# A change to a kernel

A Trainium2 kernel in raw Bass. Each change is traced through the code before it is run; then its result is given, and at the end why.

## The reference

~~~python
import numpy as np
import jax
import jax.numpy as jnp
def _softmax(x, axis=-1):
    return jax.nn.softmax(x, axis=axis)
def _gelu(x):
    return jax.nn.gelu(x, approximate=True)
def _silu(x):
    return jax.nn.silu(x)
def _sigmoid(x):
    return jax.nn.sigmoid(x)
def _layernorm(x, axis=-1, eps=1e-05):
    m = jnp.mean(x, axis=axis, keepdims=True)
    v = jnp.var(x, axis=axis, keepdims=True)
    return (x - m) / jnp.sqrt(v + eps)
def _scatter_add(tgt, idx, src, axis=0):
    return tgt.at[idx].add(src)
def _segment_sum(src, seg, n):
    return jax.ops.segment_sum(src, seg, n)
kernel_name = 'mk_adj_resnorm_d1_adj_r2_853fbe'
def setup_inputs(seed: int=0):
    np.random.seed(seed)
    _w = jnp.asarray
    def _rec_inputs():
        import jax
        import jax.numpy as jnp
        _gk = jax.random.key(seed)
        x = -0.000929 + 1 * jax.random.normal(jax.random.fold_in(_gk, 1), (8192, 64), jnp.float32)
        _a = jax.random.bernoulli(jax.random.fold_in(_gk, 2), 0.00195312, (8192, 8192))
        _a = jnp.logical_or(_a, jnp.swapaxes(_a, -1, -2))
        _a = jnp.logical_or(_a, jnp.eye(8192, dtype=bool))
        _af = _a.astype(jnp.float32)
        _af = _af * jax.random.uniform(jax.random.fold_in(_gk, 3), (8192, 8192), jnp.float32, 0.05, 1)
        adj = _af
        return (x, adj)
    x, adj = _rec_inputs()
    def _L0_gnn_setup():
        import jax, jax.numpy as jnp
        import numpy as np
        P_DROP = 0.1
        key = jax.random.key(seed)
        k1, k2, k3 = jax.random.split(key, 3)
        N, D = (8192, 64)
        x = jax.random.normal(k1, (N, D), dtype=jnp.float32)
        adj = jax.random.uniform(k2, (N, N), dtype=jnp.float32)
        u = jax.random.uniform(k3, (N, D), dtype=jnp.float32)
        return {'x': x, 'adj': adj, 'u': u}
    _L0_gnn_all = _L0_gnn_setup()
    _L0_gnn_in = {k: v for k, v in _L0_gnn_all.items() if k in ('u',)}
    del _L0_gnn_all
    return {'x': x, 'adj': adj, 'L0_gnn_u': _L0_gnn_in['u']}
def reference(x, adj, L0_gnn_u):
    import jax
    import jax.numpy as jnp
    def _L0_gnn_ref(x, adj, u):
        import jax, jax.numpy as jnp
        import numpy as np
        P_DROP = 0.1
        keep = (u >= P_DROP).astype(x.dtype)
        x_drop = x * keep / (1.0 - P_DROP)
        return jnp.matmul(adj, x_drop)
    x = _layernorm(x + _L0_gnn_ref(x, adj, L0_gnn_u), axis=-1)
    return x
_drawn_inputs = setup_inputs
def setup_inputs(seed=0):
    import zlib
    import numpy as np
    out = dict(_drawn_inputs(seed))
    spreads = {}
    factors = {}
    for name, (base, spread) in spreads.items():
        noise = np.random.default_rng([zlib.crc32(name.encode()), seed]).standard_normal(out[name].shape)
        drawn = base * np.exp(spread * noise) if base else spread * noise
        out[name] = jnp.asarray(drawn.astype(out[name].dtype))
    for name, factor in factors.items():
        out[name] = (out[name] * factor).astype(out[name].dtype)
    return out
~~~

## The kernel

This version passes the check below.

~~~python
from contextlib import ExitStack
import concourse.bass as bass
from concourse import mybir
P = 128
N = 8192
D = 64
CHUNKS = N // P
BANK = 512
HALVES = 2
BLOCK = HALVES * BANK
BLOCKS = N // BLOCK
CHUNKS_PER_BLOCK = BLOCK // P
CHUNKS_PER_HALF = CHUNKS_PER_BLOCK // HALVES
K_PER_PIECE = 2
K_PER_HALF_PIECE = 4
PIECE = K_PER_PIECE * BLOCK
PIECES = CHUNKS // K_PER_PIECE
LAST = BLOCKS * PIECES
SLOTS = 8
SPLITS = 4
GROUPS = PIECES // SLOTS
FINE_PIECES = 4
PARTS = 4
PART = PIECE // PARTS
DMA = 16
P_DROP = 0.1
EPS = 1e-5
def dropout_matmul_layernorm(nc, x, u, adj, out):
    fp32 = mybir.dt.float32
    fp32r = mybir.dt.float32r
    ALU = mybir.AluOpType
    x_dram = x.rearrange("(p c) d -> p (c d)", p=P)
    u_dram = u.rearrange("(p c) d -> p (c d)", p=P)
    out_dram = out.rearrange("(p c) d -> p (c d)", p=P)
    with ExitStack() as ctx:
        def sbuf(name, shape, dt=fp32):
            return ctx.enter_context(nc.sbuf_tensor(name, shape, dt))
        def psum(name, shape):
            return ctx.enter_context(nc.psum_tensor(name, shape, fp32))
        def semaphore(name):
            return ctx.enter_context(nc.semaphore(name))
        x_sb = sbuf("x_sb", [P, CHUNKS, D])
        dropped = sbuf("dropped", [P, CHUNKS, D])
        weights = sbuf("weights", [P, CHUNKS, 2 * D], fp32r)
        raw = sbuf("raw", [P, SLOTS, PIECE])
        high = sbuf("high", [P, SPLITS, PIECE], fp32r)
        low = sbuf("low", [P, SPLITS, PIECE], fp32r)
        join = sbuf("join", [P, D])
        sums = sbuf("sums", [P, BLOCK])
        rows = sbuf("rows", [P, CHUNKS_PER_BLOCK, D])
        stats = sbuf("stats", [P, CHUNKS_PER_BLOCK, 6])
        mean = sbuf("mean", [P, CHUNKS_PER_BLOCK])
        apart = sbuf("apart", [P, CHUNKS_PER_BLOCK])
        squares = sbuf("squares", [P, CHUNKS_PER_BLOCK])
        between = sbuf("between", [P, CHUNKS_PER_BLOCK])
        var_eps = sbuf("var_eps", [P, CHUNKS_PER_BLOCK])
        minus_half = sbuf("minus_half", [P, CHUNKS_PER_BLOCK])
        rstd = sbuf("rstd", [P, CHUNKS_PER_BLOCK])
        centred = sbuf("centred", [P, CHUNKS_PER_BLOCK, D])
        normed = sbuf("normed", [P, CHUNKS_PER_BLOCK, D])
        acc = psum("acc", [P, BLOCK])
        turned = psum("turned", [P, CHUNKS_PER_BLOCK, D])
        x_loaded = semaphore("x_loaded")
        u_loaded = semaphore("u_loaded")
        raw_loaded = [semaphore(f"raw_loaded{s}") for s in range(SLOTS)]
        part_loaded = [semaphore(f"part_loaded{f}") for f in range(FINE_PIECES * PARTS)]
        drop_scaled = semaphore("drop_scaled")
        x_dropped = semaphore("x_dropped")
        weights_high = semaphore("weights_high")
        weights_ready = semaphore("weights_ready")
        minus_half_ready = semaphore("minus_half_ready")
        join_zeroed = semaphore("join_zeroed")
        join_half = semaphore("join_half")
        join_ready = semaphore("join_ready")
        high_ready = semaphore("high_ready")
        low_ready = semaphore("low_ready")
        multiplied = semaphore("multiplied")
        sums_ready = semaphore("sums_ready")
        unit_turned = semaphore("unit_turned")
        rows_ready = semaphore("rows_ready")
        stats_ready = semaphore("stats_ready")
        parities_joined = semaphore("parities_joined")
        moments_ready = semaphore("moments_ready")
        var_ready = semaphore("var_ready")
        rstd_ready = semaphore("rstd_ready")
        centred_ready = semaphore("centred_ready")
        normed_ready = semaphore("normed_ready")
        out_stored = semaphore("out_stored")
        last_centred = semaphore("last_centred")
        last_normed = semaphore("last_normed")
        last_stored = semaphore("last_stored")
        block = ctx.enter_context(nc.Block())
        whole = slice(0, CHUNKS_PER_BLOCK)
        half = [slice(h * CHUNKS_PER_HALF, (h + 1) * CHUNKS_PER_HALF) for h in range(HALVES)]
        FIRST_FINE = LAST - FINE_PIECES
        parts = [(FIRST_FINE + f // PARTS, slice(f % PARTS * PART, (f % PARTS + 1) * PART))
                 for f in range(FINE_PIECES * PARTS)]
        def spread(values, c):
            return values[:, c].unsqueeze(2).broadcast_to([P, c.stop - c.start, D])
        @block.sync
        def _(sp):
            sp.dma_start(dropped[:, :, :], u_dram).then_inc(u_loaded, DMA)
            sp.dma_start(x_sb[:, :, :], x_dram).then_inc(x_loaded, DMA)
            for s in range(SLOTS):
                sp.dma_start(raw[:, s, :], adj[s]).then_inc(raw_loaded[s], DMA)
            def load(g, s):
                sp.wait_ge(low_ready, (g - 1) * SLOTS + s + 1)
                sp.dma_start(raw[:, s, :], adj[g * SLOTS + s]).then_inc(raw_loaded[s], DMA)
            with sp.Fori(1, BLOCKS * GROUPS - 1) as g:
                for s in range(SLOTS):
                    load(g, s)
            for s in range(SLOTS - FINE_PIECES):
                load(BLOCKS * GROUPS - 1, s)
            for f, (piece, part) in enumerate(parts):
                sp.wait_ge(low_ready, piece - SLOTS + 1)
                sp.dma_start(raw[:, piece % SLOTS, part], adj[piece][:, part]).then_inc(part_loaded[f], DMA)
            sp.wait_ge(last_normed, 1)
            start = (CHUNKS - CHUNKS_PER_HALF) * D
            sp.dma_start(out_dram[:, start:], normed[:, half[1], :]).then_inc(last_stored, DMA)
            sp.wait_ge(last_stored, DMA)
        @block.gpsimd
        def _(pool):
            nc.gpsimd.memset(minus_half[:, :], -0.5).then_inc(minus_half_ready, 1)
            nc.gpsimd.memset(join[:, :], 0.0).then_inc(join_zeroed, 1)
            pool.wait_ge(join_zeroed, 1)
            nc.gpsimd.affine_select(out=join[:, :], in_=join[:, :], compare_op=ALU.not_equal, fill=1.0,
                                    base=0, pattern=[[-1, D]], channel_multiplier=1).then_inc(join_half, 1)
            pool.wait_ge(join_half, 1)
            nc.gpsimd.affine_select(out=join[:, :], in_=join[:, :], compare_op=ALU.not_equal, fill=1.0,
                                    base=-D, pattern=[[-1, D]], channel_multiplier=1).then_inc(join_ready, 1)
            pool.wait_ge(minus_half_ready, 1)
            def scale(n, c):
                pool.wait_ge(var_ready, n + 1)
                nc.gpsimd.tensor_tensor(rstd[:, c], var_eps[:, c], minus_half[:, c],
                                        ALU.pow).then_inc(rstd_ready, 1)
            def finish(n, c, first=False):
                pool.wait_ge(moments_ready, n + 1)
                nc.gpsimd.tensor_tensor(centred[:, c, :], rows[:, c, :], spread(mean, c),
                                        ALU.subtract).then_inc(centred_ready, 1)
                scale(n, c)
                pool.wait_ge(centred_ready, n + 1)
                pool.wait_ge(rstd_ready, n + 1)
                if not first:
                    pool.wait_ge(out_stored, n * DMA)
                nc.gpsimd.tensor_tensor(normed[:, c, :], centred[:, c, :], spread(rstd, c),
                                        ALU.mult).then_inc(normed_ready, 1)
                pool.wait_ge(normed_ready, n + 1)
                width = (c.stop - c.start) * D
                pool.dma_start(out_dram[:, bass.ds(n * CHUNKS_PER_BLOCK * D, width)],
                               normed[:, c, :]).then_inc(out_stored, DMA)
            finish(0, whole, True)
            with pool.Fori(1, BLOCKS - 1) as b:
                finish(b, whole)
            finish(BLOCKS - 1, half[0])
            scale(BLOCKS, half[1])
            pool.wait_ge(out_stored, BLOCKS * DMA)
        @block.scalar
        def _(act):
            act.wait_ge(x_dropped, 1)
            nc.scalar.copy(weights[:, :, 0:D], dropped[:, :, :]).then_inc(weights_high, 1)
            def split_high(g, s, buffer_used=True):
                act.wait_ge(raw_loaded[s], (g + 1) * DMA)
                if buffer_used:
                    act.wait_ge(multiplied, g * SLOTS + s - SPLITS + 1)
                nc.scalar.copy(high[:, s % SPLITS, :], raw[:, s, :]).then_inc(high_ready, 1)
            def split_high_parts():
                for f, (piece, part) in enumerate(parts):
                    act.wait_ge(part_loaded[f], DMA)
                    act.wait_ge(multiplied, piece - SPLITS + 1)
                    nc.scalar.copy(high[:, piece % SPLITS, part],
                                   raw[:, piece % SLOTS, part]).then_inc(high_ready, 1)
            def take_sums(done, columns):
                act.wait_ge(multiplied, done)
                nc.scalar.copy(sums[:, columns], acc[:, columns]).then_inc(sums_ready, 1)
            for s in range(SLOTS):
                split_high(0, s, s >= SPLITS)
            with act.Fori(0, BLOCKS - 1) as b:
                with act.Fori(1, GROUPS) as g:
                    for s in range(SLOTS):
                        split_high(b * GROUPS + g, s)
                for s in range(SLOTS):
                    split_high((b + 1) * GROUPS, s)
                    if s == 1:
                        take_sums((b + 1) * PIECES, slice(0, BLOCK))
            group = (BLOCKS - 1) * GROUPS
            with act.Fori(1, GROUPS // HALVES) as g:
                for s in range(SLOTS):
                    split_high(group + g, s)
            for s in range(SLOTS):
                split_high(group + GROUPS // HALVES, s)
                if s == 1:
                    take_sums(LAST - PIECES // HALVES, slice(0, BANK))
            for s in range(SLOTS - FINE_PIECES):
                split_high(group + GROUPS - 1, s)
            split_high_parts()
            take_sums(FIRST_FINE + len(parts), slice(BANK, BLOCK))
        @block.vector
        def _(dve):
            dve.wait_ge(u_loaded, DMA)
            nc.vector.tensor_scalar(dropped[:, :, :], dropped[:, :, :], P_DROP, 1.0 / (1.0 - P_DROP),
                                    ALU.is_ge, ALU.mult).then_inc(drop_scaled, 1)
            dve.wait_ge(drop_scaled, 1)
            dve.wait_ge(x_loaded, DMA)
            nc.vector.tensor_tensor(dropped[:, :, :], dropped[:, :, :], x_sb[:, :, :],
                                    ALU.mult).then_inc(x_dropped, 1)
            dve.wait_ge(weights_high, 1)
            nc.vector.tensor_tensor(weights[:, :, D:2 * D], dropped[:, :, :],
                                    weights[:, :, 0:D].bitcast(fp32),
                                    ALU.subtract).then_inc(weights_ready, 1)
            def split_low(g, s):
                dve.wait_ge(high_ready, g * SLOTS + s + 1)
                nc.vector.tensor_tensor(low[:, s % SPLITS, :], raw[:, s, :],
                                        high[:, s % SPLITS, :].bitcast(fp32),
                                        ALU.subtract).then_inc(low_ready, 1)
            def split_low_parts():
                for f, (piece, part) in enumerate(parts):
                    dve.wait_ge(high_ready, FIRST_FINE + f + 1)
                    nc.vector.tensor_tensor(low[:, piece % SPLITS, part], raw[:, piece % SLOTS, part],
                                            high[:, piece % SPLITS, part].bitcast(fp32),
                                            ALU.subtract).then_inc(low_ready, 1)
            def statistics(n, c, residual, used=None):
                dve.wait_ge(unit_turned, n + 1)
                if used is not None:
                    dve.wait_ge(normed_ready, used)
                nc.vector.tensor_tensor(rows[:, c, :], turned[:, c, :], residual,
                                        ALU.add).then_inc(rows_ready, 1)
                dve.wait_ge(rows_ready, n + 1)
                for i in range(c.start, c.stop):
                    last = nc.vector.bn_stats(stats[:, i, :], rows[:, i, :])
                last.then_inc(stats_ready, 1)
                dve.wait_ge(stats_ready, n + 1)
                nc.vector.tensor_tensor(mean[:, c], stats[:, c, 1], stats[:, c, 4], ALU.add)
                nc.vector.tensor_tensor(apart[:, c], stats[:, c, 1], stats[:, c, 4], ALU.subtract)
                nc.vector.tensor_tensor(squares[:, c], stats[:, c, 2], stats[:, c, 5],
                                        ALU.add).then_inc(parities_joined, 1)
                dve.wait_ge(parities_joined, n + 1)
                nc.vector.scalar_tensor_tensor(between[:, c], apart[:, c], 0.25, apart[:, c],
                                               ALU.mult, ALU.mult)
                nc.vector.tensor_scalar(squares[:, c], squares[:, c], 1.0 / D, EPS, ALU.mult, ALU.add)
                nc.vector.tensor_scalar(mean[:, c], mean[:, c], 0.5, None,
                                        ALU.mult).then_inc(moments_ready, 1)
                dve.wait_ge(moments_ready, n + 1)
                nc.vector.tensor_tensor(var_eps[:, c], squares[:, c], between[:, c],
                                        ALU.add).then_inc(var_ready, 1)
            def middle_block(b, used):
                with dve.Fori(1, GROUPS) as g:
                    for s in range(SLOTS):
                        split_low(b * GROUPS + g, s)
                for s in range(SLOTS):
                    split_low((b + 1) * GROUPS, s)
                    if s == SLOTS - 3:
                        residual = x_sb[:, bass.ds(b * CHUNKS_PER_BLOCK, CHUNKS_PER_BLOCK), :]
                        statistics(b, whole, residual, used)
            for s in range(SLOTS):
                split_low(0, s)
            middle_block(0, None)
            with dve.Fori(1, BLOCKS - 1) as b:
                middle_block(b, b)
            x_last = x_sb[:, CHUNKS - CHUNKS_PER_BLOCK:, :]
            group = (BLOCKS - 1) * GROUPS
            with dve.Fori(1, GROUPS // HALVES) as g:
                for s in range(SLOTS):
                    split_low(group + g, s)
            for s in range(SLOTS):
                split_low(group + GROUPS // HALVES, s)
                if s == SLOTS - 3:
                    statistics(BLOCKS - 1, half[0], x_last[:, half[0], :], BLOCKS - 1)
            for s in range(SLOTS - FINE_PIECES):
                split_low(group + GROUPS - 1, s)
            split_low_parts()
            c = half[1]
            statistics(BLOCKS, c, x_last[:, c, :])
            nc.vector.tensor_tensor(centred[:, c, :], rows[:, c, :], spread(mean, c),
                                    ALU.subtract).then_inc(last_centred, 1)
            dve.wait_ge(last_centred, 1)
            dve.wait_ge(rstd_ready, BLOCKS + 1)
            dve.wait_ge(out_stored, (BLOCKS - 1) * DMA)
            nc.vector.tensor_tensor(normed[:, c, :], centred[:, c, :], spread(rstd, c),
                                    ALU.mult).then_inc(last_normed, 1)
        @block.tensor
        def _(pe):
            def multiply_chunk(k, buffer, start, banks):
                for split in (high, low):
                    for n, bank in enumerate(banks):
                        last = nc.tensor.matmul(
                            acc[:, bank * BANK:(bank + 1) * BANK], weights[:, k, :],
                            split[:, buffer, start + n * BANK:start + (n + 1) * BANK],
                            start=(k == 0 and split is high), stop=(k == CHUNKS - 1 and split is low))
                return last
            def multiply(b, i):
                pe.wait_ge(low_ready, b * PIECES + i + 1)
                for j in range(K_PER_PIECE):
                    last = multiply_chunk(i * K_PER_PIECE + j, i % SPLITS, j * BLOCK, range(HALVES))
                last.then_inc(multiplied, 1)
            def multiply_half(h, i):
                piece = LAST - PIECES + h * PIECES // HALVES + i
                pe.wait_ge(low_ready, piece + 1)
                for j in range(K_PER_HALF_PIECE):
                    last = multiply_chunk(i * K_PER_HALF_PIECE + j, piece % SPLITS, j * BANK, (h,))
                last.then_inc(multiplied, 1)
            def multiply_parts():
                for f, (piece, part) in enumerate(parts):
                    pe.wait_ge(low_ready, FIRST_FINE + f + 1)
                    for start in range(part.start, part.stop, BANK):
                        k = CHUNKS - (LAST - piece) * K_PER_HALF_PIECE + start // BANK
                        last = multiply_chunk(k, piece % SPLITS, start, (HALVES - 1,))
                    last.then_inc(multiplied, 1)
            def turn(n, c):
                pe.wait_ge(sums_ready, n + 1)
                for i in range(c.start, c.stop):
                    last = nc.tensor.matmul(turned[:, i, :], sums[:, i * P:(i + 1) * P], join[:, :],
                                            start=True, stop=True)
                last.then_inc(unit_turned, 1)
            pe.wait_ge(weights_ready, 1)
            pe.wait_ge(join_ready, 1)
            with pe.Fori(0, BLOCKS - 1) as b:
                for i in range(PIECES):
                    multiply(b, i)
                turn(b, whole)
            for i in range(PIECES // HALVES):
                multiply_half(0, i)
            for i in range(2):
                multiply_half(1, i)
            turn(BLOCKS - 1, half[0])
            for i in range(2, PIECES // HALVES - FINE_PIECES):
                multiply_half(1, i)
            multiply_parts()
            turn(BLOCKS, half[1])
def kernel(x, adj, L0_gnn_u):
    import numpy as np
    import concourse.bacc as bacc
    from concourse.bass_utils import run_bass_kernel_spmd
    by_block = np.asarray(adj).reshape(P, BLOCKS, HALVES, CHUNKS_PER_HALF, P, CHUNKS)
    full = by_block[:, :-1].reshape(P, BLOCKS - 1, CHUNKS_PER_BLOCK, P, PIECES, K_PER_PIECE)
    full = full.transpose(1, 4, 3, 5, 2, 0).reshape(-1, P, PIECE)
    last = by_block[:, -1].reshape(P, HALVES, CHUNKS_PER_HALF, P, PIECES // HALVES, K_PER_HALF_PIECE)
    last = last.transpose(1, 4, 3, 5, 2, 0).reshape(-1, P, PIECE)
    arrays = {
        "x_dram": np.ascontiguousarray(x),
        "u_dram": np.ascontiguousarray(L0_gnn_u),
        "adj_dram": np.concatenate([full, last]),
    }
    nc = bacc.Bacc("TRN2", target_bir_lowering=False, num_devices=1)
    fp32 = mybir.dt.float32
    args = [nc.dram_tensor(name, a.shape, fp32, kind="ExternalInput").ap() for name, a in arrays.items()]
    out = nc.dram_tensor("out_dram", (N, D), fp32, kind="ExternalOutput").ap()
    dropout_matmul_layernorm(nc, *args, out)
    got = run_bass_kernel_spmd(nc, [arrays], core_ids=[0])
    return got.results[0]["out_dram"]
~~~

## The check

Each version is built for the chip and then run in the instruction-level simulator with its race detector on. The run must end, and the outputs must be finite and agree with the reference within bounds. A version can fail by a data race, a semaphore race, a deadlock, NaN or inf, wrong values, a read of memory that it has not written, or a refusal by the build. The simulator fills memory that was never written with NaN and refuses most reads of bytes that still belong to an earlier tile.

## Change 1, to the kernel above

~~~diff
--- before.py
+++ after.py
@@ -5,195 +5,92 @@
 N = 8192
 D = 64
 CHUNKS = N // P
-BANK = 512
-HALVES = 2
-BLOCK = HALVES * BANK
-BLOCKS = N // BLOCK
-CHUNKS_PER_BLOCK = BLOCK // P
-CHUNKS_PER_HALF = CHUNKS_PER_BLOCK // HALVES
-K_PER_PIECE = 2
-K_PER_HALF_PIECE = 4
-PIECE = K_PER_PIECE * BLOCK
-PIECES = CHUNKS // K_PER_PIECE
-LAST = BLOCKS * PIECES
-SLOTS = 8
-SPLITS = 4
-GROUPS = PIECES // SLOTS
-FINE_PIECES = 4
-PARTS = 4
-PART = PIECE // PARTS
+BLOCKS = N // P
+SLOTS = 4
+ROUNDS = BLOCKS // SLOTS
+GROUP = 8
+GROUPS = BLOCKS // GROUP
+LAST = BLOCKS - 1
+FINE = [(0, 32), (32, 48), (48, 56), (56, 60), (60, 64)]
 DMA = 16
 P_DROP = 0.1
 EPS = 1e-5
 def dropout_matmul_layernorm(nc, x, u, adj, out):
     fp32 = mybir.dt.float32
-    fp32r = mybir.dt.float32r
     ALU = mybir.AluOpType
     x_dram = x.rearrange("(p c) d -> p (c d)", p=P)
     u_dram = u.rearrange("(p c) d -> p (c d)", p=P)
     out_dram = out.rearrange("(p c) d -> p (c d)", p=P)
     with ExitStack() as ctx:
-        def sbuf(name, shape, dt=fp32):
-            return ctx.enter_context(nc.sbuf_tensor(name, shape, dt))
-        def psum(name, shape):
-            return ctx.enter_context(nc.psum_tensor(name, shape, fp32))
+        def sbuf(name, shape):
+            return ctx.enter_context(nc.sbuf_tensor(name, shape, fp32))
         def semaphore(name):
             return ctx.enter_context(nc.semaphore(name))
         x_sb = sbuf("x_sb", [P, CHUNKS, D])
         dropped = sbuf("dropped", [P, CHUNKS, D])
-        weights = sbuf("weights", [P, CHUNKS, 2 * D], fp32r)
-        raw = sbuf("raw", [P, SLOTS, PIECE])
-        high = sbuf("high", [P, SPLITS, PIECE], fp32r)
-        low = sbuf("low", [P, SPLITS, PIECE], fp32r)
-        join = sbuf("join", [P, D])
-        sums = sbuf("sums", [P, BLOCK])
-        rows = sbuf("rows", [P, CHUNKS_PER_BLOCK, D])
-        stats = sbuf("stats", [P, CHUNKS_PER_BLOCK, 6])
-        mean = sbuf("mean", [P, CHUNKS_PER_BLOCK])
-        apart = sbuf("apart", [P, CHUNKS_PER_BLOCK])
-        squares = sbuf("squares", [P, CHUNKS_PER_BLOCK])
-        between = sbuf("between", [P, CHUNKS_PER_BLOCK])
-        var_eps = sbuf("var_eps", [P, CHUNKS_PER_BLOCK])
-        minus_half = sbuf("minus_half", [P, CHUNKS_PER_BLOCK])
-        rstd = sbuf("rstd", [P, CHUNKS_PER_BLOCK])
-        centred = sbuf("centred", [P, CHUNKS_PER_BLOCK, D])
-        normed = sbuf("normed", [P, CHUNKS_PER_BLOCK, D])
-        acc = psum("acc", [P, BLOCK])
-        turned = psum("turned", [P, CHUNKS_PER_BLOCK, D])
+        raw = sbuf("raw", [P, SLOTS, CHUNKS, P])
+        rows = sbuf("rows", [P, GROUP, D])
+        stats = sbuf("stats", [P, GROUP, 6])
+        moments = sbuf("moments", [P, GROUP, 2])
+        var_eps = sbuf("var_eps", [P, GROUP])
+        minus_half = sbuf("minus_half", [P, GROUP])
+        rstd = sbuf("rstd", [P, GROUP])
+        normed = sbuf("normed", [P, GROUP, D])
+        acc = ctx.enter_context(nc.psum_tensor("acc", [P, SLOTS, 512], fp32))
         x_loaded = semaphore("x_loaded")
         u_loaded = semaphore("u_loaded")
         raw_loaded = [semaphore(f"raw_loaded{s}") for s in range(SLOTS)]
-        part_loaded = [semaphore(f"part_loaded{f}") for f in range(FINE_PIECES * PARTS)]
+        fine_loaded = [semaphore(f"fine_loaded{f}") for f in range(len(FINE))]
         drop_scaled = semaphore("drop_scaled")
         x_dropped = semaphore("x_dropped")
-        weights_high = semaphore("weights_high")
-        weights_ready = semaphore("weights_ready")
         minus_half_ready = semaphore("minus_half_ready")
-        join_zeroed = semaphore("join_zeroed")
-        join_half = semaphore("join_half")
-        join_ready = semaphore("join_ready")
-        high_ready = semaphore("high_ready")
-        low_ready = semaphore("low_ready")
-        multiplied = semaphore("multiplied")
-        sums_ready = semaphore("sums_ready")
-        unit_turned = semaphore("unit_turned")
+        block_summed = semaphore("block_summed")
         rows_ready = semaphore("rows_ready")
         stats_ready = semaphore("stats_ready")
-        parities_joined = semaphore("parities_joined")
         moments_ready = semaphore("moments_ready")
         var_ready = semaphore("var_ready")
         rstd_ready = semaphore("rstd_ready")
-        centred_ready = semaphore("centred_ready")
         normed_ready = semaphore("normed_ready")
         out_stored = semaphore("out_stored")
-        last_centred = semaphore("last_centred")
-        last_normed = semaphore("last_normed")
-        last_stored = semaphore("last_stored")
         block = ctx.enter_context(nc.Block())
-        whole = slice(0, CHUNKS_PER_BLOCK)
-        half = [slice(h * CHUNKS_PER_HALF, (h + 1) * CHUNKS_PER_HALF) for h in range(HALVES)]
-        FIRST_FINE = LAST - FINE_PIECES
-        parts = [(FIRST_FINE + f // PARTS, slice(f % PARTS * PART, (f % PARTS + 1) * PART))
-                 for f in range(FINE_PIECES * PARTS)]
-        def spread(values, c):
-            return values[:, c].unsqueeze(2).broadcast_to([P, c.stop - c.start, D])
+        whole = slice(0, GROUP)
+        most = slice(0, GROUP - 1)
+        final = slice(GROUP - 1, GROUP)
         @block.sync
         def _(sp):
             sp.dma_start(dropped[:, :, :], u_dram).then_inc(u_loaded, DMA)
             sp.dma_start(x_sb[:, :, :], x_dram).then_inc(x_loaded, DMA)
             for s in range(SLOTS):
-                sp.dma_start(raw[:, s, :], adj[s]).then_inc(raw_loaded[s], DMA)
-            def load(g, s):
-                sp.wait_ge(low_ready, (g - 1) * SLOTS + s + 1)
-                sp.dma_start(raw[:, s, :], adj[g * SLOTS + s]).then_inc(raw_loaded[s], DMA)
-            with sp.Fori(1, BLOCKS * GROUPS - 1) as g:
+                sp.dma_start(raw[:, s, :, :], adj[s]).then_inc(raw_loaded[s], DMA)
+            with sp.Fori(1, ROUNDS - 1) as g:
                 for s in range(SLOTS):
-                    load(g, s)
-            for s in range(SLOTS - FINE_PIECES):
-                load(BLOCKS * GROUPS - 1, s)
-            for f, (piece, part) in enumerate(parts):
-                sp.wait_ge(low_ready, piece - SLOTS + 1)
-                sp.dma_start(raw[:, piece % SLOTS, part], adj[piece][:, part]).then_inc(part_loaded[f], DMA)
-            sp.wait_ge(last_normed, 1)
-            start = (CHUNKS - CHUNKS_PER_HALF) * D
-            sp.dma_start(out_dram[:, start:], normed[:, half[1], :]).then_inc(last_stored, DMA)
-            sp.wait_ge(last_stored, DMA)
-        @block.gpsimd
-        def _(pool):
-            nc.gpsimd.memset(minus_half[:, :], -0.5).then_inc(minus_half_ready, 1)
-            nc.gpsimd.memset(join[:, :], 0.0).then_inc(join_zeroed, 1)
-            pool.wait_ge(join_zeroed, 1)
-            nc.gpsimd.affine_select(out=join[:, :], in_=join[:, :], compare_op=ALU.not_equal, fill=1.0,
-                                    base=0, pattern=[[-1, D]], channel_multiplier=1).then_inc(join_half, 1)
-            pool.wait_ge(join_half, 1)
-            nc.gpsimd.affine_select(out=join[:, :], in_=join[:, :], compare_op=ALU.not_equal, fill=1.0,
-                                    base=-D, pattern=[[-1, D]], channel_multiplier=1).then_inc(join_ready, 1)
-            pool.wait_ge(minus_half_ready, 1)
-            def scale(n, c):
-                pool.wait_ge(var_ready, n + 1)
-                nc.gpsimd.tensor_tensor(rstd[:, c], var_eps[:, c], minus_half[:, c],
-                                        ALU.pow).then_inc(rstd_ready, 1)
-            def finish(n, c, first=False):
-                pool.wait_ge(moments_ready, n + 1)
-                nc.gpsimd.tensor_tensor(centred[:, c, :], rows[:, c, :], spread(mean, c),
-                                        ALU.subtract).then_inc(centred_ready, 1)
-                scale(n, c)
-                pool.wait_ge(centred_ready, n + 1)
-                pool.wait_ge(rstd_ready, n + 1)
-                if not first:
-                    pool.wait_ge(out_stored, n * DMA)
-                nc.gpsimd.tensor_tensor(normed[:, c, :], centred[:, c, :], spread(rstd, c),
-                                        ALU.mult).then_inc(normed_ready, 1)
-                pool.wait_ge(normed_ready, n + 1)
-                width = (c.stop - c.start) * D
-                pool.dma_start(out_dram[:, bass.ds(n * CHUNKS_PER_BLOCK * D, width)],
-                               normed[:, c, :]).then_inc(out_stored, DMA)
-            finish(0, whole, True)
-            with pool.Fori(1, BLOCKS - 1) as b:
-                finish(b, whole)
-            finish(BLOCKS - 1, half[0])
-            scale(BLOCKS, half[1])
-            pool.wait_ge(out_stored, BLOCKS * DMA)
-        @block.scalar
-        def _(act):
-            act.wait_ge(x_dropped, 1)
-            nc.scalar.copy(weights[:, :, 0:D], dropped[:, :, :]).then_inc(weights_high, 1)
-            def split_high(g, s, buffer_used=True):
-                act.wait_ge(raw_loaded[s], (g + 1) * DMA)
-                if buffer_used:
-                    act.wait_ge(multiplied, g * SLOTS + s - SPLITS + 1)
-                nc.scalar.copy(high[:, s % SPLITS, :], raw[:, s, :]).then_inc(high_ready, 1)
-            def split_high_parts():
-                for f, (piece, part) in enumerate(parts):
-                    act.wait_ge(part_loaded[f], DMA)
-                    act.wait_ge(multiplied, piece - SPLITS + 1)
-                    nc.scalar.copy(high[:, piece % SPLITS, part],
-                                   raw[:, piece % SLOTS, part]).then_inc(high_ready, 1)
-            def take_sums(done, columns):
-                act.wait_ge(multiplied, done)
-                nc.scalar.copy(sums[:, columns], acc[:, columns]).then_inc(sums_ready, 1)
-            for s in range(SLOTS):
-                split_high(0, s, s >= SPLITS)
-            with act.Fori(0, BLOCKS - 1) as b:
-                with act.Fori(1, GROUPS) as g:
-                    for s in range(SLOTS):
-                        split_high(b * GROUPS + g, s)
+                    sp.wait_ge(rows_ready, (g - 1) * SLOTS + s + 1)
+                    sp.dma_start(raw[:, s, :, :], adj[g * SLOTS + s]).then_inc(raw_loaded[s], DMA)
+            for s in range(SLOTS - 1):
+                sp.wait_ge(rows_ready, (ROUNDS - 2) * SLOTS + s + 1)
+                sp.dma_start(raw[:, s, :, :], adj[(ROUNDS - 1) * SLOTS + s]).then_inc(raw_loaded[s], DMA)
+            sp.wait_ge(rows_ready, LAST - SLOTS + 1)
+            for f, (c0, c1) in enumerate(FINE):
+                sp.dma_start(raw[:, SLOTS - 1, c0:c1, :], adj[LAST][:, c0 * P:c1 * P]).then_inc(fine_loaded[f], DMA)
+        @block.tensor
+        def _(pe):
+            def multiply(s, c0, c1):
+                for c in range(c0, c1):
+                    last = nc.tensor.matmul(acc[:, s, 0:D], raw[:, s, c, :], dropped[:, c, :],
+                                            start=(c == 0), stop=(c == CHUNKS - 1))
+                return last
+            pe.wait_ge(x_dropped, 1)
+            with pe.Fori(0, ROUNDS - 1) as g:
                 for s in range(SLOTS):
-                    split_high((b + 1) * GROUPS, s)
-                    if s == 1:
-                        take_sums((b + 1) * PIECES, slice(0, BLOCK))
-            group = (BLOCKS - 1) * GROUPS
-            with act.Fori(1, GROUPS // HALVES) as g:
-                for s in range(SLOTS):
-                    split_high(group + g, s)
-            for s in range(SLOTS):
-                split_high(group + GROUPS // HALVES, s)
-                if s == 1:
-                    take_sums(LAST - PIECES // HALVES, slice(0, BANK))
-            for s in range(SLOTS - FINE_PIECES):
-                split_high(group + GROUPS - 1, s)
-            split_high_parts()
-            take_sums(FIRST_FINE + len(parts), slice(BANK, BLOCK))
+                    pe.wait_ge(raw_loaded[s], (g + 1) * DMA)
+                    multiply(s, 0, CHUNKS).then_inc(block_summed, 1)
+            for s in range(SLOTS - 1):
+                pe.wait_ge(raw_loaded[s], ROUNDS * DMA)
+                multiply(s, 0, CHUNKS).then_inc(block_summed, 1)
+            for f, (c0, c1) in enumerate(FINE):
+                pe.wait_ge(fine_loaded[f], DMA)
+                last = multiply(SLOTS - 1, c0, c1)
+            last.then_inc(block_summed, 1)
         @block.vector
         def _(dve):
             dve.wait_ge(u_loaded, DMA)
@@ -203,142 +100,70 @@
             dve.wait_ge(x_loaded, DMA)
             nc.vector.tensor_tensor(dropped[:, :, :], dropped[:, :, :], x_sb[:, :, :],
                                     ALU.mult).then_inc(x_dropped, 1)
-            dve.wait_ge(weights_high, 1)
-            nc.vector.tensor_tensor(weights[:, :, D:2 * D], dropped[:, :, :],
-                                    weights[:, :, 0:D].bitcast(fp32),
-                                    ALU.subtract).then_inc(weights_ready, 1)
-            def split_low(g, s):
-                dve.wait_ge(high_ready, g * SLOTS + s + 1)
-                nc.vector.tensor_tensor(low[:, s % SPLITS, :], raw[:, s, :],
-                                        high[:, s % SPLITS, :].bitcast(fp32),
-                                        ALU.subtract).then_inc(low_ready, 1)
-            def split_low_parts():
-                for f, (piece, part) in enumerate(parts):
-                    dve.wait_ge(high_ready, FIRST_FINE + f + 1)
-                    nc.vector.tensor_tensor(low[:, piece % SPLITS, part], raw[:, piece % SLOTS, part],
-                                            high[:, piece % SPLITS, part].bitcast(fp32),
-                                            ALU.subtract).then_inc(low_ready, 1)
-            def statistics(n, c, residual, used=None):
-                dve.wait_ge(unit_turned, n + 1)
+            def statistics(first_block, c, used=None):
                 if used is not None:
                     dve.wait_ge(normed_ready, used)
-                nc.vector.tensor_tensor(rows[:, c, :], turned[:, c, :], residual,
-                                        ALU.add).then_inc(rows_ready, 1)
-                dve.wait_ge(rows_ready, n + 1)
                 for i in range(c.start, c.stop):
-                    last = nc.vector.bn_stats(stats[:, i, :], rows[:, i, :])
-                last.then_inc(stats_ready, 1)
-                dve.wait_ge(stats_ready, n + 1)
-                nc.vector.tensor_tensor(mean[:, c], stats[:, c, 1], stats[:, c, 4], ALU.add)
-                nc.vector.tensor_tensor(apart[:, c], stats[:, c, 1], stats[:, c, 4], ALU.subtract)
-                nc.vector.tensor_tensor(squares[:, c], stats[:, c, 2], stats[:, c, 5],
-                                        ALU.add).then_inc(parities_joined, 1)
-                dve.wait_ge(parities_joined, n + 1)
-                nc.vector.scalar_tensor_tensor(between[:, c], apart[:, c], 0.25, apart[:, c],
-                                               ALU.mult, ALU.mult)
-                nc.vector.tensor_scalar(squares[:, c], squares[:, c], 1.0 / D, EPS, ALU.mult, ALU.add)
-                nc.vector.tensor_scalar(mean[:, c], mean[:, c], 0.5, None,
-                                        ALU.mult).then_inc(moments_ready, 1)
-                dve.wait_ge(moments_ready, n + 1)
-                nc.vector.tensor_tensor(var_eps[:, c], squares[:, c], between[:, c],
+                    b = first_block + i
+                    dve.wait_ge(block_summed, b + 1)
+                    nc.vector.tensor_tensor(rows[:, i, :], acc[:, i % SLOTS, 0:D],
+                                            x_sb[:, b, :], ALU.add).then_inc(rows_ready, 1)
+                    dve.wait_ge(rows_ready, b + 1)
+                    nc.vector.bn_stats(stats[:, i, :], rows[:, i, :]).then_inc(stats_ready, 1)
+                    dve.wait_ge(stats_ready, b + 1)
+                    nc.vector.bn_aggr(moments[:, i, :], stats[:, i, :]).then_inc(moments_ready, 1)
+            def normalise(n, first_block, c, stores=None):
+                dve.wait_ge(moments_ready, first_block + c.stop)
+                nc.vector.tensor_scalar(var_eps[:, c], moments[:, c, 1], EPS, None,
                                         ALU.add).then_inc(var_ready, 1)
-            def middle_block(b, used):
-                with dve.Fori(1, GROUPS) as g:
-                    for s in range(SLOTS):
-                        split_low(b * GROUPS + g, s)
-                for s in range(SLOTS):
-                    split_low((b + 1) * GROUPS, s)
-                    if s == SLOTS - 3:
-                        residual = x_sb[:, bass.ds(b * CHUNKS_PER_BLOCK, CHUNKS_PER_BLOCK), :]
-                        statistics(b, whole, residual, used)
-            for s in range(SLOTS):
-                split_low(0, s)
-            middle_block(0, None)
-            with dve.Fori(1, BLOCKS - 1) as b:
-                middle_block(b, b)
-            x_last = x_sb[:, CHUNKS - CHUNKS_PER_BLOCK:, :]
-            group = (BLOCKS - 1) * GROUPS
-            with dve.Fori(1, GROUPS // HALVES) as g:
-                for s in range(SLOTS):
-                    split_low(group + g, s)
-            for s in range(SLOTS):
-                split_low(group + GROUPS // HALVES, s)
-                if s == SLOTS - 3:
-                    statistics(BLOCKS - 1, half[0], x_last[:, half[0], :], BLOCKS - 1)
-            for s in range(SLOTS - FINE_PIECES):
-                split_low(group + GROUPS - 1, s)
-            split_low_parts()
-            c = half[1]
-            statistics(BLOCKS, c, x_last[:, c, :])
-            nc.vector.tensor_tensor(centred[:, c, :], rows[:, c, :], spread(mean, c),
-                                    ALU.subtract).then_inc(last_centred, 1)
-            dve.wait_ge(last_centred, 1)
-            dve.wait_ge(rstd_ready, BLOCKS + 1)
-            dve.wait_ge(out_stored, (BLOCKS - 1) * DMA)
-            nc.vector.tensor_tensor(normed[:, c, :], centred[:, c, :], spread(rstd, c),
-                                    ALU.mult).then_inc(last_normed, 1)
-        @block.tensor
-        def _(pe):
-            def multiply_chunk(k, buffer, start, banks):
-                for split in (high, low):
-                    for n, bank in enumerate(banks):
-                        last = nc.tensor.matmul(
-                            acc[:, bank * BANK:(bank + 1) * BANK], weights[:, k, :],
-                            split[:, buffer, start + n * BANK:start + (n + 1) * BANK],
-                            start=(k == 0 and split is high), stop=(k == CHUNKS - 1 and split is low))
-                return last
-            def multiply(b, i):
-                pe.wait_ge(low_ready, b * PIECES + i + 1)
-                for j in range(K_PER_PIECE):
-                    last = multiply_chunk(i * K_PER_PIECE + j, i % SPLITS, j * BLOCK, range(HALVES))
-                last.then_inc(multiplied, 1)
-            def multiply_half(h, i):
-                piece = LAST - PIECES + h * PIECES // HALVES + i
-                pe.wait_ge(low_ready, piece + 1)
-                for j in range(K_PER_HALF_PIECE):
-                    last = multiply_chunk(i * K_PER_HALF_PIECE + j, piece % SPLITS, j * BANK, (h,))
-                last.then_inc(multiplied, 1)
-            def multiply_parts():
-                for f, (piece, part) in enumerate(parts):
-                    pe.wait_ge(low_ready, FIRST_FINE + f + 1)
-                    for start in range(part.start, part.stop, BANK):
-                        k = CHUNKS - (LAST - piece) * K_PER_HALF_PIECE + start // BANK
-                        last = multiply_chunk(k, piece % SPLITS, start, (HALVES - 1,))
-                    last.then_inc(multiplied, 1)
-            def turn(n, c):
-                pe.wait_ge(sums_ready, n + 1)
+                dve.wait_ge(rstd_ready, n + 1)
+                if stores is not None:
+                    dve.wait_ge(out_stored, stores * DMA)
                 for i in range(c.start, c.stop):
-                    last = nc.tensor.matmul(turned[:, i, :], sums[:, i * P:(i + 1) * P], join[:, :],
-                                            start=True, stop=True)
-                last.then_inc(unit_turned, 1)
-            pe.wait_ge(weights_ready, 1)
-            pe.wait_ge(join_ready, 1)
-            with pe.Fori(0, BLOCKS - 1) as b:
-                for i in range(PIECES):
-                    multiply(b, i)
-                turn(b, whole)
-            for i in range(PIECES // HALVES):
-                multiply_half(0, i)
-            for i in range(2):
-                multiply_half(1, i)
-            turn(BLOCKS - 1, half[0])
-            for i in range(2, PIECES // HALVES - FINE_PIECES):
-                multiply_half(1, i)
-            multiply_parts()
-            turn(BLOCKS, half[1])
+                    last = nc.vector.tensor_scalar(normed[:, i, :], rows[:, i, :], moments[:, i, 0:1],
+                                                   rstd[:, i:i + 1], ALU.subtract, ALU.mult)
+                last.then_inc(normed_ready, 1)
+            statistics(0, whole)
+            normalise(0, 0, whole)
+            for g in range(1, GROUPS - 1):
+                statistics(g * GROUP, whole, g)
+                normalise(g, g * GROUP, whole, g)
+            statistics(BLOCKS - GROUP, most, GROUPS - 1)
+            normalise(GROUPS - 1, BLOCKS - GROUP, most, GROUPS - 1)
+            statistics(BLOCKS - GROUP, final, GROUPS - 1)
+            normalise(GROUPS, BLOCKS - GROUP, final)
+        @block.gpsimd
+        def _(pool):
+            nc.gpsimd.memset(minus_half[:, :], -0.5).then_inc(minus_half_ready, 1)
+            pool.wait_ge(minus_half_ready, 1)
+            def scale(n, c):
+                pool.wait_ge(var_ready, n + 1)
+                nc.gpsimd.tensor_tensor(rstd[:, c], var_eps[:, c], minus_half[:, c],
+                                        ALU.pow).then_inc(rstd_ready, 1)
+            with pool.Fori(0, GROUPS - 1) as g:
+                scale(g, whole)
+            scale(GROUPS - 1, most)
+            scale(GROUPS, final)
+        @block.scalar
+        def _(act):
+            with act.Fori(0, GROUPS - 1) as g:
+                act.wait_ge(normed_ready, g + 1)
+                act.dma_start(out_dram[:, bass.ds(g * GROUP * D, GROUP * D)],
+                              normed[:, :, :]).then_inc(out_stored, DMA)
+            act.wait_ge(normed_ready, GROUPS)
+            act.dma_start(out_dram[:, (BLOCKS - GROUP) * D:LAST * D], normed[:, most, :]).then_inc(out_stored, DMA)
+            act.wait_ge(normed_ready, GROUPS + 1)
+            act.dma_start(out_dram[:, LAST * D:], normed[:, final, :]).then_inc(out_stored, DMA)
+            act.wait_ge(out_stored, (GROUPS + 1) * DMA)
 def kernel(x, adj, L0_gnn_u):
     import numpy as np
     import concourse.bacc as bacc
     from concourse.bass_utils import run_bass_kernel_spmd
-    by_block = np.asarray(adj).reshape(P, BLOCKS, HALVES, CHUNKS_PER_HALF, P, CHUNKS)
-    full = by_block[:, :-1].reshape(P, BLOCKS - 1, CHUNKS_PER_BLOCK, P, PIECES, K_PER_PIECE)
-    full = full.transpose(1, 4, 3, 5, 2, 0).reshape(-1, P, PIECE)
-    last = by_block[:, -1].reshape(P, HALVES, CHUNKS_PER_HALF, P, PIECES // HALVES, K_PER_HALF_PIECE)
-    last = last.transpose(1, 4, 3, 5, 2, 0).reshape(-1, P, PIECE)
+    pieces = np.asarray(adj).reshape(P, BLOCKS, P, CHUNKS).transpose(1, 2, 3, 0)
     arrays = {
         "x_dram": np.ascontiguousarray(x),
         "u_dram": np.ascontiguousarray(L0_gnn_u),
-        "adj_dram": np.concatenate([full, last]),
+        "adj_dram": np.ascontiguousarray(pieces).reshape(BLOCKS, P, CHUNKS * P),
     }
     nc = bacc.Bacc("TRN2", target_bir_lowering=False, num_devices=1)
     fp32 = mybir.dt.float32
~~~

### Trace

1. Hunks in order.
 - Constants: BLOCKS = 64, CHUNKS = 64, SLOTS = 4, ROUNDS = 16, GROUP = 8, GROUPS = 8, LAST = 63, and FINE has five ranges over 0..64.
 - Buffers: the fp32r splits, `join`, `sums`, `centred` and `turned` go. `raw` is [P, 4, 64, 128], `moments` is new, and `acc` is [P, 4, 512].
 - Semaphores: `fine_loaded[0..4]` and `block_summed` are new. The split, turn and last_* ones go.
 - SP: loads gated by `rows_ready`, with the last block in five parts.
 - PE: plain fp32 matmuls, 64 per block.
 - DVE: `bn_stats`, `bn_aggr` and the normalising `tensor_scalar`.
 - Pool: the `minus_half` memset and the `pow`. ACT: only the stores.
 - Host: one transpose of `adj`.

2. Layout. `x_dram` puts row p*64+c at partition p, chunk c. The host reshape (128, 64, 128, 64) splits the adjacency row into p_out*64+b and its column into p_in*64+c. Transpose (1, 2, 3, 0) gives [b, p_in, c, p_out]. `raw[:, s, c, :]` is therefore [p_in, p_out], and with `dropped[:, c, :]` as moving operand the matmul sums over p_in. Over 64 chunks this yields rows p_out*64+b in `acc[:, s, 0:D]`. The residual `x_sb[:, b, :]` is row p*64+b, and stores at column b*64 of `out_dram` match. The mapping is consistent.

3. Space. `raw` is 4*64*128*4 = 131072 bytes, `x_sb` and `dropped` are 16384 each, and the rest is about 4.5 KB. That is near 168 KB against roughly 208 KiB. `acc` takes 4*2048 bytes, one bank per slot.

4. Load reuse. Could a DMA overwrite `raw` slot s while PE reads it? At g=1, s=0 SP waits for `rows_ready` 1. DVE raises that after `block_summed` 1, which sits on chunk 63's matmul of block 0. The Trainium skill's TensorE page says matmuls start and complete in program order, so all 64 have finished. At g=14, s=3 the wait is 56 and block 59 loads over block 55. The tail waits 57, 58, 59 for blocks 60..62, then LAST-SLOTS+1 = 60 for block 63 over block 59. Each reuse is one full round later.

5. Load counts. `raw_loaded[3]` gets 15 loads, and PE's loop g=0..14 waits up to 15*16 = 240. Slots 0..2 get 16 loads, and PE's tail waits 256. Could two loads of one slot share a count? Load g of a slot is issued only after `rows_ready` of the slot's previous block, which PE finished after waiting for its load. One is in flight at a time. The five fine parts have a semaphore each.

6. PSUM reuse. PE has no direct wait on DVE before overwriting `acc[:, s]`; does anything order it? For block 4, PE waits `raw_loaded[0]` >= 32. That load was issued after `rows_ready` >= 1, raised by the DVE add that read `acc[:, 0]`. For block 63, `fine_loaded[0]` follows `rows_ready` >= 60, the read of block 59 from bank 3. The chain through SP closes it. While DVE reads block b's bank, PE can be at most in the banks of b+1..b+3: block b+4 needs the very read in question. DVE's bank `i % SLOTS` equals b%4, because first_block is a multiple of 8.

7. Accumulation flags. `start` is true only at c=0 and `stop` only at c=63, and each bank holds one group. The fine ranges (0,32), (32,48), (48,56), (56,60), (60,64) cover every chunk once, and only the first has c=0. `last` after the loop is chunk 63. `block_summed` totals 60+3+1 = 64, which DVE's last wait needs. `dropped` is complete by `x_dropped` 1.

8. DVE statistics. The read of `rows[:, i, :]` waits `rows_ready` b+1, and the `bn_aggr` read waits `stats_ready` b+1. `bn_stats` over 64 elements writes six values, and `bn_aggr` gives mean and population variance, as `jnp.var` does. The add has one PSUM input and one SBUF input, which is legal. `normalise` waits `moments_ready` for first_block+c.stop: 8 for group 0, 16 for group 1, 63 for `most`, 64 for `final`. Those equal the counts raised.

9. DVE buffer reuse. Group 1 rewrites `rows` after `normed_ready` >= 1, on the last of group 0's eight scalings; VectorE is strict FIFO. `moments` was read by the same instructions. `stats` was read by `bn_aggr`, whose semaphore was awaited in `normalise`. For `final`, the wait is 7: index 7 was last used in group 6, whose scaling raised 7. `most` touches only indices 0..6, so a missing wait for 8 costs nothing.

10. Pool exchange. `var_ready` is raised for n=0..8, nine times. Pool's loop handles n=0..6, then 7 and 8. Does rewriting `rstd` race with DVE's earlier reads? For n=1 Pool waits `var_ready` 2, issued by DVE after its `normed_ready` >= 1 wait. `var_eps` is rewritten after DVE's `rstd_ready` wait for the previous group. At `final`, `rstd[:, 7:8]` is disjoint from the columns being read for `most`. `minus_half` is awaited after its memset.

11. Stores. `normalise(g)` waits `out_stored` >= g*16 before writing `normed`. For g=1 that needs store 0, which ACT issues on `normed_ready` 1. For `most` it needs 7*16, all of stores 0..6. `final` passes no `stores`: is `normed[:, 7, :]` still being read? Its last reader was store 6, already complete by the 7*16 wait earlier on DVE, and the `most` store reads indices 0..6. Those last two stores may be in flight together on one semaphore, but the only later wait is (GROUPS+1)*16 = 144, which requires both in full. No partial count is used.

12. Deadlock. SP waits on DVE rows, DVE waits on PE, and PE on already issued loads. DVE waits on Pool, which waits on a `var_ready` issued just before, and on a store whose `normed_ready` is already raised. ACT waits on nothing else. No cycle appears.

13. Operand legality. Both pointer scalars, `moments[:, i, 0:1]` and `rstd[:, i:i + 1]`, are fp32 [P, 1] in SBUF. Every operand starts at partition 0. fp32 matmul with 128 stationary and 64 moving columns fits one bank. Pool touches only SBUF. The loads pair a three-dimensional SBUF view with a two-dimensional DRAM row of equal element count, 64*128 = 8192, and partition stays in dim 0. Rows are 32 KiB contiguous, far from the descriptor limit. The ACT queue is an HWDGE issuer, and its stores neither cast nor accumulate.

14. Values. Full fp32 products replace the split, so precision does not fall below the three-way split's aim. EPS is added to variance, then raised to -0.5; the argument is positive.

15. Weighing. No fault was found. The riskiest access is PE's overwrite of an `acc` bank without its own wait on DVE, closed by `sp.wait_ge(rows_ready, (g - 1) * SLOTS + s + 1)` ahead of the load that PE awaits. The remaining doubt is an unseen builder rule on `bn_aggr` or view shapes. The forecast is a pass.

Verdict before the run: it passes the check (chance of passing: 92 in 100).

### Result

The version passed the check.

## Why change 1 passed

A near version failed with a data race:

~~~text
RaceCondition: Single-core race (core 0)
WRITE(rows) without proper synchronization with prior op READ(rows) which is DVE instruction #28, but this WRITE is only synchronized with DVE instructions through #27.
Prior Instruction I-717 : DVE TensorScalarPtr wait:S[rstd_ready]>=1 out=[dt.float32@normed_set:[[512, 128], [1, 64]]] in=[dt.float32@rows_set:[[512, 128], [1, 64]], dt.float32@moments_set:[[16, 128], [1, 1]], dt.float32@rstd_set:[[8, 128], [1, 1]]] op0=AluOpType.subtract reverse0=False op1=AluOpType.mult reverse1=False apply_transpose=False is_tensor_scalar_addr=False is_scalar_tensor_tensor=False is_tensor_tensor_scan=False negate_second_output=False 
[cut]
~~~

From that version to this one:

~~~diff
--- before.py
+++ after.py
@@ -101,5 +101,7 @@
             nc.vector.tensor_tensor(dropped[:, :, :], dropped[:, :, :], x_sb[:, :, :],
                                     ALU.mult).then_inc(x_dropped, 1)
-            def statistics(first_block, c):
+            def statistics(first_block, c, used=None):
+                if used is not None:
+                    dve.wait_ge(normed_ready, used)
                 for i in range(c.start, c.stop):
                     b = first_block + i
@@ -125,9 +127,9 @@
             normalise(0, 0, whole)
             for g in range(1, GROUPS - 1):
-                statistics(g * GROUP, whole)
+                statistics(g * GROUP, whole, g)
                 normalise(g, g * GROUP, whole, g)
-            statistics(BLOCKS - GROUP, most)
+            statistics(BLOCKS - GROUP, most, GROUPS - 1)
             normalise(GROUPS - 1, BLOCKS - GROUP, most, GROUPS - 1)
-            statistics(BLOCKS - GROUP, final)
+            statistics(BLOCKS - GROUP, final, GROUPS - 1)
             normalise(GROUPS, BLOCKS - GROUP, final)
         @block.gpsimd
~~~

The weakest place is the reuse of `rows`. Group g adds into `rows[:, i, :]`, which the previous group's scaling still reads on the same engine.

`dve.wait_ge(normed_ready, used)` with `used` = g orders them. `last.then_inc(normed_ready, 1)` sits on the eighth scaling, and VectorE is strict FIFO (skill page), so the count covers all eight. `final` waits for 7, raised by group 6, the last reader of index 7.

The near version lacks this wait. Its message names a WRITE(rows) synchronised only through DVE #27, against a read in #28. Counting compute instructions gives 2 for dropout, 24 for eight blocks and 1 for `var_eps`, so #28 is group 0's first scaling. It carries the printed wait `rstd_ready` >= 1. The writer is cut; it is likely group 1's first add. The `rstd_ready` wait reaches back only to #27, through `var_ready`.

The deciding rule comes from the message: program order on DVE does not order a write after an earlier read; a wait or an explicit drain must. The skill page's same-engine measurement covers read-after-write only. Damage on a chip from the near version is not run.

`acc` reuse holds by another chain: `rows_ready` gates the load that PE awaits.

The trace in hindsight. The forecast was right. Step 9 decided it: it names the `normed_ready` wait before `rows` is rewritten and recounts the value 7 for `final`. Step 6 closes the PSUM banks through SP.

Step 12 is false in "ACT waits on nothing else": ACT also waits for its own stores, `act.wait_ge(out_stored, (GROUPS + 1) * DMA)`. Seven loop stores plus two make nine, 9*16 = 144, so the wait ends; step 11 had this count. Step 12 is also wrong that PE waits on "already issued loads": from block 4 on, SP issues the load only after `rows_ready` of the block four earlier, as step 6 says. That chain always reaches back four blocks, so there is still no cycle.

Step 14's claim on precision rested on no printed figure; the check's bounds were met. Its "three-way split" is false: the old kernel split `adj` and the weights into `high` and low parts, two each, and summed all four products. The pass also settles step 15's doubt about `bn_aggr` and view shapes in the build. Step 15 ranked the `acc` overwrite as riskiest; the near run shows the `rows` rewrite failing when its wait is absent.

To carry over. When a single buffer is reused across groups in raw Bass, look for a semaphore wait or an explicit drain between the last read and the next write even when both are on VectorE, and check that the wait's increment sits on the last reader, on a later compute instruction of its engine, or, as in the `acc` chain, on an instruction issued behind a wait or drain that already covers the last reader.
